# A change to a kernel

A Trainium2 kernel in raw Bass. Each change is traced through the code before it is run; then its result is given, and at the end why.

## The inputs

From the reference program:

~~~python
kernel_name = 'mk_gnn_preln_d4_gnn_r8_570dd1'
~~~

The reference program's inputs, by name, type and shape:

~~~text
x: float32 [6250, 64]
src: int32 [206250]
dst: int32 [206250]
edge_attr_32: float32 [206250, 32]
edge_attr_64: float32 [206250, 64]
L0_gnn_beta: float32 [1]
L1_gnn_eps: float32 [1]
L1_gnn_W1: float32 [64, 128]
L1_gnn_b1: float32 [128]
L1_gnn_gamma1: float32 [128]
L1_gnn_beta1: float32 [128]
L1_gnn_W2: float32 [128, 64]
L1_gnn_b2: float32 [64]
L1_gnn_gamma2: float32 [64]
L1_gnn_beta2: float32 [64]
L2_gnn_W_e: float32 [160, 64]
L2_gnn_b_e: float32 [64]
L2_gnn_W_v: float32 [128, 64]
L2_gnn_b_v: float32 [64]
~~~

## The kernel

This version passes the check below. Parts that the changes do not touch are left out, as marked.

~~~python
import numpy as np
import concourse.bass as bass
from concourse import mybir
from contextlib import ExitStack
F32 = mybir.dt.float32
I32 = mybir.dt.int32
I16 = mybir.dt.int16
ALU = mybir.AluOpType
ACT = mybir.ActivationFunctionType
AX = mybir.AxisListType
N, E, D = 6250, 206250, 64
D_EDGE = 32
P = 128
NT = -(-N // P)
NPAD = P * NT
# ... lines 16 to 21 stand in the diff
NO_NODE = 16384
MAX_PASSES = N // W + 1
BIG = 1.0e30
LN_EPS = BN_EPS = 1e-5
ROW0 = D + 2
# ... lines 27 to 33 stand in the diff
    with ctx:
        def sb(name, shape, dt=F32):
            return ctx.enter_context(nc.sbuf_tensor(name, shape, dt))
        def ps(name, shape):
            return ctx.enter_context(nc.psum_tensor(name, shape, F32))
        def sem(name):
            return ctx.enter_context(nc.semaphore(name))
        def dram(name, shape, dt=F32):
            return nc.dram_tensor(name, shape, dt, kind="Internal").ap()
        h0_rows = dram("h0_rows", (NPAD, ROW0))
        h_rows = [dram(f"h_rows{i}", (NPAD, D)) for i in range(3)]
        win_rows = [dram(f"win_rows{i}", (NROWS, D)) for i in range(2)]
# ... lines 46 to 52 stand in the diff
        arena = sb("arena", [P, NT * ST0])
        state = arena[:, :].rearrange("p (t f) -> p t f", f=ST0)
        cat = arena[:, 0:NT * 2 * D].rearrange("p (t f) -> p t f", f=2 * D)
        y1t = arena[:, 0:NPAD]
        hT = sb("hT", [P, NPAD])
        ident = sb("ident", [P, P])
        ones = sb("ones", [P, P])
        col = sb("col", [P, 8, NT])
        w1_sb = sb("w1_sb", [D, 2 * D])
        w2_sb = sb("w2_sb", [2 * D, D])
        wsd_sb = sb("wsd_sb", [D + 1, 2 * D])
        wv_sb = sb("wv_sb", [2 * D, D])
        bv_sb = sb("bv_sb", [P, D])
        par = sb("par", [P, 8])
# ... lines 67 to 73 stand in the diff
        base = sb("base", [1, C], I32)
# ... lines 75 to 82 stand in the diff
        lhs = sb("lhs", [W + D_EDGE, 2, EC])
        off_window = sb("off_window", [W, 2, EC])
# ... lines 85 to 94 stand in the diff
        ps_a = ps("ps_a", [P, 512])
        ps_b = ps("ps_b", [P, 512])
        banks = [ps_t[:, 4 * i:4 * i + 4, :].rearrange("p a b -> p (a b)") for i in range(4)]
        def iota_rows():
            return iota_row[:, 1, :].rearrange("p (o w) -> p o w", o=1).to_broadcast([P, G, W])
        def per_edge(a):
            return a.rearrange("p (g o) -> p g o", o=1).to_broadcast([P, G, W])
        def per_node(a):
            return a.rearrange("p (t o) -> p t o", o=1).to_broadcast([P, NT, D])
        def node_rows(table, width):
            return table[0:NPAD, 0:width].rearrange("(p t) f -> p t f", t=NT)
        s_load = sem("s_load")
        s_vec = sem("s_vec")
        s_act = sem("s_act")
        s_pool = sem("s_pool")
# ... lines 110 to 116 stand in the diff
            counts[which.name] = counts.get(which.name, 0) + by
            return counts.get(which.name, 0)
        def at(which):
            return counts.get(which.name, 0)
        def link(eng, ins):
            eng.wait_ge(s_vec, bump(s_vec, ins))
        with nc.Block() as block:
            @block.sync
            def _(sp):
                def load(dst, src):
                    bump(s_load, sp.dma_start(dst, src), 16)
                load(x[:, :, :], x_in.rearrange("(p t) f -> p t f", t=NT))
                load(src_sb[:, :], src_c)
                load(arena[:, 0:T].bitcast(I32), dst_c)
                load(hT[0:C, 0:EC].bitcast(I32), dst_r)
                with nc.allow_non_contiguous_dma("a value per partition"):
                    load(par[:, 0:1], b1.rearrange("(p o) -> p o", o=1))
                    load(par[:, 1:2], gamma1.rearrange("(p o) -> p o", o=1))
                    load(par[:, 2:3], beta1.rearrange("(p o) -> p o", o=1))
                    load(par[0:D, 3:4], b2.rearrange("(p o) -> p o", o=1))
                    load(par[0:D, 4:5], gamma2.rearrange("(p o) -> p o", o=1))
                    load(par[0:D, 5:6], beta2.rearrange("(p o) -> p o", o=1))
                    load(par[:, 6:7], beta.rearrange("(p o) -> p o", o=1).to_broadcast([P, 1]))
                    load(par[:, 7:8], eps.rearrange("(p o) -> p o", o=1).to_broadcast([P, 1]))
# ... lines 141 to 143 left out
                load(wsd_sb[0:D, D:2 * D], w_e[D + D_EDGE:2 * D + D_EDGE, :])
                load(wsd_sb[D:D + 1, D:2 * D], b_e.rearrange("(o f) -> o f", o=1))
                for j in range(2):
                    load(win[W:W + D_EDGE, j, :], w_e[D:D + D_EDGE, :])
                load(wv_sb[:, :], w_v)
                load(bv_sb[:, :], b_v.rearrange("(o f) -> o f", o=1).to_broadcast([P, D]))
            @block.gpsimd
            def _(pool):
                pool.memset(ident[:, :], 0.0).then_inc(s_pool, 1)
                pool.wait_ge(s_pool, 1)
                pool.affine_select(out=ident[:, :], in_=ident[:, :], compare_op=ALU.not_equal, fill=1.0,
                                   base=0, pattern=[[-1, P]], channel_multiplier=1).then_inc(s_pool, 1)
                pool.iota(iota_row[:, 0, :], pattern=[[1, W]], base=0, channel_multiplier=0,
                          allow_small_or_imprecise_dtypes=True).then_inc(s_pool, 1)
                pool.iota(iota_col[:, 0:1], pattern=[[0, 1]], base=0, channel_multiplier=1,
                          allow_small_or_imprecise_dtypes=True).then_inc(s_pool, 1)
                pool.wait_ge(s_pool, 4)
            @block.vector
# ... lines 162 to 168 stand in the diff
            @block.vector
            def _(dve):
                dst, dstf, real = hT[0:C, 0:EC].bitcast(I32), hT[0:C, 2048:2048 + EC], hT[0:C, 4096:4096 + EC]
                link(dve, dve.tensor_copy(dstf, dst))
                link(dve, dve.tensor_reduce(stat[0:C, 0:1], dstf, AX.X, ALU.min))
                link(dve, dve.tensor_scalar(real, dstf, float(N), None, ALU.is_lt))
                link(dve, dve.tensor_tensor(real, dstf, real, ALU.mult))
                link(dve, dve.tensor_reduce(stat[0:C, 2:3], real, AX.X, ALU.max))
                link(dve, dve.tensor_tensor(stat[0:C, 1:2], stat[0:C, 2:3], stat[0:C, 0:1], ALU.subtract))
                counts["spans known"] = at(s_vec)
                link(dve, dve.tensor_scalar(rel16[0:C, :], dstf, stat[0:C, 0:1], None, ALU.subtract))
                counts["rows relative"] = at(s_vec)
                dve.wait_ge(s_spans, 16)
                link(dve, dve.tensor_copy(base0[0:1, :], spans[0:1, :, 0]))
                link(dve, dve.tensor_reduce(stat[0:1, 4:5], spans[0:1, :, 1], AX.X, ALU.max))
# ... lines 184 to 186 left out
                link(dve, dve.tensor_scalar(passes[0:1, 1:2], passes[0:1, 0:1], 1.0, None, ALU.add))
                link(dve, dve.tensor_copy(dcol[:, 0:T], arena[:, 0:T].bitcast(I32)))
                link(dve, dve.tensor_tensor(
                    dcol[:, 0:T].rearrange("p (c g) -> p c g", g=G),
                    dcol[:, 0:T].rearrange("p (c g) -> p c g", g=G),
                    spans[:, :, 0:1].to_broadcast([P, C, G]), ALU.subtract))
            @block.sync
            def _(sp):
                sp.wait_ge(s_vec, counts["spans known"])
                sp.dma_start(span_d, stat[0:C, 0:2]).then_inc(s_store, 16)
                sp.wait_ge(s_store, 16)
                sp.dma_start(spans[:, :, :], span_d.rearrange("(o c) f -> o c f", o=1)
# ... lines 199 to 207 stand in the diff
                link(dve, dve.memset(arena[:, :], 0.0))
                link(dve, dve.memset(state[:, :, S_MAX:S_MAX + 1], -BIG))
                counts["zeroed"] = at(s_vec)
            @block.sync
            def _(sp):
                sp.wait_ge(s_vec, counts["zeroed"])
                bump(s_store, sp.dma_start(node_rows(state0, ST0), state), 16)
                bump(s_store, sp.dma_start(state0[NPAD:NROWS, :], state[:, 0, :]), 16)
                for table in sums + win_rows:
                    bump(s_store, sp.dma_start(node_rows(table, D), tmp[:, :, :]), 16)
                    bump(s_store, sp.dma_start(table[NPAD:NROWS, :], tmp[:, 0, :]), 16)
                sp.wait_ge(s_store, at(s_store))
        def layernorm_relu():
            mean, var = col[:, 0, :], col[:, 1, :]
            with nc.Block() as block:
                @block.vector
                def _(dve):
                    link(dve, dve.tensor_reduce(mean, x[:, :, :], AX.X, ALU.add))
                    link(dve, dve.tensor_scalar(mean, mean, 1.0 / D, None, ALU.mult))
                    link(dve, dve.tensor_tensor(h[:, :, :], x[:, :, :], per_node(mean), ALU.subtract))
                    link(dve, dve.tensor_tensor(tmp[:, :, :], h[:, :, :], h[:, :, :], ALU.mult))
                    link(dve, dve.tensor_reduce(var, tmp[:, :, :], AX.X, ALU.add))
                    link(dve, dve.tensor_scalar(var, var, 1.0 / D, LN_EPS, ALU.mult, ALU.add))
                    counts["variance"] = at(s_vec)
# ... lines 232 to 236 left out
                def _(act):
                    act.wait_ge(s_vec, counts["variance"])
                    bump(s_act, act.activation(var, var, ACT.Sqrt))
        def transpose_nodes(rows, width, to):
            first, done = at(s_pe), at(s_vec)
            by_node = to.rearrange("f (p t) -> f t p", t=NT)
            starts = list(range(0, NT, 4))
            with nc.Block() as block:
                @block.tensor
                def _(pe):
                    for n, t0 in enumerate(starts):
                        if n >= 2:
                            pe.wait_ge(s_vec, done + n - 1)
                        for t in range(t0, min(t0 + 4, NT)):
                            last = pe.transpose(banks[n % 2][0:width, (t - t0) * P:(t - t0 + 1) * P],
# ... lines 252 to 262 left out
        def project(weights, rows_in, to, bias, gamma, shift, width, stats):
            pe0, act0 = at(s_pe), at(s_act)
            mv, scale = bna[0:width, 0:2], bna[0:width, 2:3]
# ... lines 266 to 290 left out
            with nc.Block() as block:
                @block.vector
                def _(dve):
                    dve.wait_ge(s_act, at(s_act) + 1)
                    link(dve, dve.reciprocal(scale, scale))
                    link(dve, dve.tensor_tensor(scale, scale, gamma, ALU.mult))
                    link(dve, dve.tensor_tensor(bna[0:width, 3:4], mv[:, 0:1], scale, ALU.mult))
                    link(dve, dve.tensor_tensor(bna[0:width, 4:5], shift, bna[0:width, 3:4], ALU.subtract))
                    counts["affine"] = at(s_vec)
                @block.scalar
                def _(act):
                    bump(s_act, act.activation(scale, scale, ACT.Sqrt))
                    act.wait_ge(s_vec, counts["affine"])
                    bump(s_act, act.activation(to, to, ACT.Relu, scale=scale, bias=bna[0:width, 4:5]))
                    act.wait_ge(s_act, at(s_act))
        def store_rows(pairs):
            with nc.Block() as block:
                @block.sync
                def _(sp):
                    for table, rows in pairs:
                        bump(s_store, sp.dma_start(table, rows), 16)
                    sp.wait_ge(s_store, at(s_store))
        def load_rows(rows, table):
            with nc.Block() as block:
                @block.sync
                def _(sp):
# ... lines 317 to 326 stand in the diff
        def start_counts(eng, *names):
            for name in names:
                eng.sem_inc(e[name], START[name])
        def start_windows():
            with nc.Block() as block:
                @block.vector
                def _(dve):
                    bump(s_vec, dve.tensor_copy(base[:, :], base0[:, :]))
                    bump(s_vec, dve.tensor_copy(iota_row[:, 1, :], iota_row[:, 0, :]))
                    link(dve, dve.tensor_copy(iota_col[:, 1:2], iota_col[:, 0:1]))
        def next_windows():
            with nc.Block() as block:
                @block.vector
                def _(dve):
                    dve.tensor_scalar(base[:, :], base[:, :], float(W), float(N), ALU.add, ALU.min)
                    dve.tensor_scalar(iota_row[:, 1, :], iota_row[:, 1, :], float(W), None, ALU.add)
                    dve.tensor_scalar(iota_col[:, 1:2], iota_col[:, 1:2], float(W), None, ALU.add)
        def over_windows(one_pass):
            start_windows()
            n = nc.values_load(passes[0:1, 1:2], min_val=1, max_val=MAX_PASSES)
# ... lines 347 to 364 stand in the diff
                    for t in range(G):
                        pool.indirect_dma_start(
# ... lines 367 to 524 stand in the diff
        def sum_pass(table, total):
            with nc.Block() as block:
                @block.gpsimd
                def _(pool):
                    gather_chunks(pool, table, D)
# ... lines 530 to 553 stand in the diff
                            dve.tensor_tensor(st_out[:, 0:D], st_in[:, 0:D], ps_a[0:W, 0:D],
# ... lines 555 to 563 stand in the diff
            act.dma_start(st_in[:, 0:D], rows).then_inc(e["state"], 16)
            act.wait_ge(e["merged"], done("merged", k))
            act.dma_start(rows, st_out[:, 0:D]).then_inc(e["stored"], 16)
            act.wait_ge(e["stored"], k * 16 + 16)
        def message_pass():
            with nc.Block() as block:
                @block.gpsimd
                def _(pool):
# ... lines 572 to 622 stand in the diff
                            dve.tensor_tensor(weighted[:, :, :], g[:, j, :, 0:D], ps_x[:, 0:G, :],
                                              ALU.add).then_inc(e["score"], 1)
                            dve.wait_ge(e["state"], k * 16 + 16)
                            dve.wait_ge(e["summed"], done("summed", k))
                            dve.tensor_tensor(st_out[:, 0:D], st_in[:, 0:D], ps_a[0:W, 0:D],
# ... lines 628 to 636 stand in the diff
                            act.activation(weighted[:, :, :], weighted[:, :, :], ACT.Relu
                                           ).then_inc(e["p"], 1)
                            act.wait_ge(e["merged"], done("merged", k))
                            act.dma_start(rows, st_out[:, 0:D]).then_inc(e["stored"], 16)
                            act.wait_ge(e["stored"], k * 16 + 16)
        layernorm_relu()
        norm, inv = col[:, 0, :], col[:, 1, :]
        with nc.Block() as block:
            @block.vector
            def _(dve):
                link(dve, dve.tensor_tensor(tmp[:, :, :], h[:, :, :], h[:, :, :], ALU.mult))
                link(dve, dve.tensor_reduce(norm, tmp[:, :, :], AX.X, ALU.add))
                counts["squares"] = at(s_vec)
                link(dve, dve.tensor_copy(state[:, :, 0:D], h[:, :, :]))
                link(dve, dve.memset(state[:, :, D:D + 1], 1.0))
# ... lines 652 to 654 left out
                link(dve, dve.tensor_copy(state[:, :, D + 1:D + 2], col[:, 1, :].rearrange("p (t o) -> p t o", o=1)))
                link(dve, dve.tensor_tensor(tmp[:, :, :], h[:, :, :], per_node(inv), ALU.mult))
            @block.scalar
            def _(act):
                act.wait_ge(s_vec, counts["squares"])
                bump(s_act, act.activation(norm, norm, ACT.Sqrt))
        store_rows([(node_rows(h0_rows, ROW0), state[:, :, 0:ROW0]), (node_rows(win_rows[0], D), tmp[:, :, :])])
# ... lines 662 to 688 left out
        with nc.Block() as block:
# ... lines 690 to 693 left out
            def _(pe):
                for n, t0 in enumerate(starts):
                    if n >= 2:
                        pe.wait_ge(s_vec, vec0 + n - 1)
                    for t in range(t0, min(t0 + 8, NT)):
                        last = pe.transpose(banks[n % 2][:, (t - t0) * D:(t - t0 + 1) * D], by_node[:, t, :],
# ... lines 700 to 712 left out
        with nc.Block() as block:
# ... lines 714 to 718 left out
            def _(pe):
                pe.wait_ge(s_vec, vec0 + 1)
                for n, t0 in enumerate(starts):
                    if n >= 2:
                        pe.wait_ge(s_vec, vec0 + n)
                    for t in range(t0, min(t0 + 4, NT)):
                        last = pe.matmul(banks[n % 2][:, (t - t0) * P:(t - t0 + 1) * P], hT_nodes[:, t, :],
# ... lines 726 to 745 left out
        with nc.Block() as block:
# ... lines 747 to 750 left out
            def _(pe):
                for n, t0 in enumerate(starts):
                    if n >= 2:
                        pe.wait_ge(s_vec, vec0 + n - 1)
                    for t in range(t0, min(t0 + 8, NT)):
                        last = pe.matmul(banks[n % 2][:, (t - t0) * D:(t - t0 + 1) * D], cat_nodes[:, t, :],
# ... lines 757 to 772 left out
        with nc.Block() as block:
# ... lines 774 to 778 left out
            def _(sp):
                sp.wait_ge(s_vec, counts["x"])
                bump(s_store, sp.dma_start(out.rearrange("(p t) f -> p t f", t=NT), x[:, :, :]), 16)
                sp.wait_ge(s_store, at(s_store))
# ... lines 783 to 793 left out
def lay_out(inputs):
# ... lines 795 to 798 left out
    dst = edges(a["dst"].astype(np.int32), NO_NODE)
# ... lines 800 to 812 left out
~~~

## The check

Each version is built for the chip and then run in the instruction-level simulator with its race detector on. The run must end, and the outputs must be finite and agree with the reference within bounds. A version can fail by a data race, a semaphore race, a deadlock, NaN or inf, wrong values, a read of memory that it has not written, or a refusal by the build. The simulator fills memory that was never written with NaN and refuses most reads of bytes that still belong to an earlier tile.

## Change 1, to the kernel above

~~~diff
--- before.py
+++ after.py
@@ -16,6 +16,8 @@
 NROWS = NPAD + P
 G = 14
 C = -(-E // (P * G))
+NS = 4
+GROUPS = C // NS
 T = C * G
 EC = G * P
 W = 64
@@ -27,7 +29,7 @@
 ST0 = 2 * D + 3
 S_DEN, S_MAX, S_EA, S_DEG = D, D + 1, D + 2, 2 * D + 2
 NQ = -(-NPAD // 512)
-assert C % 2 == 0 and N + W <= NROWS
+assert C % NS == 0 and NS % 2 == 0 and N + W <= NROWS
 def gnn_layers(nc, x_in, src_c, dst_c, dst_r, ea32_t, ea64_c, beta, eps, w1, b1, gamma1, beta1,
                w2, b2, gamma2, beta2, w_e, b_e, w_v, b_v, out):
     ctx = ExitStack()
@@ -46,7 +48,7 @@
         state0 = dram("state0", (NROWS, ST0))
         sums = [dram(f"sums{i}", (NROWS, D)) for i in range(3)]
         span_d = dram("span_d", (C, 2))
-        rel_rows = dram("rel_rows", (C + 1, EC), I16)
+        rel_rows = dram("rel_rows", (C, EC), I16)
         x = sb("x", [P, NT, D])
         h = sb("h", [P, NT, D])
         tmp = sb("tmp", [P, NT, D])
@@ -67,7 +69,7 @@
         bn1 = sb("bn1", [P, NQ, 6])
         bna = sb("bna", [P, 8])
         src_sb = sb("src_sb", [P, T], I32)
-        dcol = sb("dcol", [P, T + G])
+        dcol = sb("dcol", [P, T])
         iota_row = sb("iota_row", [P, 2, W])
         iota_col = sb("iota_col", [P, 2])
         base0 = sb("base0", [1, C], I32)
@@ -75,8 +77,8 @@
         spans = sb("spans", [P, C, 2])
         stat = sb("stat", [P, 8])
         passes = sb("passes", [1, 2], I32)
-        idx = sb("idx", [P, 2, G], I32)
-        g = sb("g", [P, 2, G, ROW0])
+        idx = sb("idx", [P, NS, G], I32)
+        g = sb("g", [P, NS, G, ROW0])
         onehot = sb("onehot", [P, 2, G, W])
         weighted = sb("weighted", [P, G, W])
         product = sb("product", [P, G, W])
@@ -85,10 +87,10 @@
         drow = sb("drow", [W, 2, EC], I16)
         ea = sb("ea", [P, 2, G, D + 1])
         win = sb("win", [W + D_EDGE, 2, D])
-        sc = sb("sc", [P, 4, G])
+        sc = sb("sc", [P, 2, 4, G])
         st_in = sb("st_in", [W, ST0])
         st_out = sb("st_out", [W, ST0])
-        mrg = sb("mrg", [W, 8])
+        mrg = sb("mrg", [W, 2, 8])
         rel16 = weighted[:, :, :].rearrange("p g w -> p (g w)").bitcast(I16)[:, 0:EC]
         ps_x = ps("ps_x", [P, 16, W])
         ps_t = ps("ps_t", [P, 16, P])
@@ -110,7 +112,6 @@
         s_pe = sem("s_pe")
         s_store = sem("s_store")
         s_spans = sem("s_spans")
-        d_step = sem("d_step")
         counts = {}
         def bump(which, ins, by=1):
             ins.then_inc(which, by)
@@ -162,7 +163,6 @@
             def _(dve):
                 dve.memset(ea[:, :, :, D:D + 1], 1.0)
                 dve.memset(wsd_sb[D:D + 1, 0:D], 0.0)
-                dve.memset(dcol[:, T:T + G], float(NO_NODE))
                 link(dve, dve.memset(tmp[:, :, :], 0.0))
                 dve.wait_ge(s_load, at(s_load))
         with nc.Block() as block:
@@ -199,9 +199,8 @@
                              .to_broadcast([P, C, 2])).then_inc(s_spans, 16)
                 sp.wait_ge(s_vec, counts["rows relative"])
                 sp.dma_start(rel_rows[0:C, :], rel16[0:C, :]).then_inc(s_store, 16)
-                sp.dma_start(rel_rows[C:C + 1, :], rel16[0:1, :]).then_inc(s_store, 16)
-                sp.wait_ge(s_store, 48)
-                counts[s_store.name] = 48
+                sp.wait_ge(s_store, 32)
+                counts[s_store.name] = 32
         with nc.Block() as block:
             @block.vector
             def _(dve):
@@ -317,10 +316,10 @@
                     bump(s_load, sp.dma_start(rows, table), 16)
                     sp.wait_ge(s_load, at(s_load))
         e = {name: sem("e_" + name) for name in (
-            "idx", "gathering", "reducing", "loading", "product", "columns", "rows0", "rows1", "rel0", "rel1", "attr0", "attr1", "win0", "win1", "hot", "dst",
+            "idx", "gathering", "reducing", "loading", "product", "columns", "dot", "new_top", "scaled", "spreading", "rows0", "rows1", "rows2", "rows3", "rel0", "rel1", "attr0", "attr1", "win0", "win1", "hot", "dst",
             "score", "spread", "top", "topped", "lowered", "p", "weighted", "summed", "attr_summed",
             "state", "pair", "scales", "merged", "stored")}
-        START = {"hot": 2, "dst": 2, "summed": 2, "attr_summed": 2,
+        START = {"hot": 2, "dst": 2, "summed": 4, "attr_summed": 2, "topped": 2,
                  "lowered": 1, "merged": 1, "top": 1, "score": 1, "product": 1}
         def done(name, k):
             return k + 1 + START.get(name, 0)
@@ -347,18 +346,16 @@
             with nc.Fori(0, n):
                 nc.gpsimd.dma_reset()
                 nc.all_engine_barrier()
-                for s in [*e.values(), d_step]:
+                for s in e.values():
                     nc.sync.sem_clear(s)
                 nc.all_engine_barrier()
                 one_pass()
                 next_windows()
-        def chunks(eng):
-            return eng.Fori(0, C // 2)
         def gather_chunks(pool, table, width):
-            with pool.Fori(0, C // 2) as i:
-                for j in range(2):
-                    k = i * 2 + j
-                    pool.wait_ge(e["summed"], done("summed", k - 2))
+            with pool.Fori(0, GROUPS) as i:
+                for j in range(NS):
+                    k = i * NS + j
+                    pool.wait_ge(e["summed"], done("summed", k - NS))
                     pool.tensor_copy(idx[:, j, :], src_sb[:, bass.ds(k * G, G)]).then_inc(e["idx"], 1)
                     pool.wait_ge(e["idx"], k + 1)
                     pool.sem_inc(e["gathering"], 1)
@@ -367,158 +364,178 @@
                             g[:, j, t, 0:width], None, table,
                             bass.IndirectOffsetOnAxis(ap=idx[:, j, t:t + 1], axis=0)
                         ).then_inc(e[f"rows{j}"], 16)
-            for j in range(2):
-                pool.wait_ge(e[f"rows{j}"], C // 2 * G * 16)
+            for j in range(NS):
+                pool.wait_ge(e[f"rows{j}"], GROUPS * G * 16)
         def window_of(eng, k):
             return eng.value_load(base[0:1, bass.ds(k, 1)], min_val=0, max_val=N)
         def attention_pass():
+            def loads(i, j):
+                return i * (NS * 8) + j // 2 * 16 + 16
+            def over_chunks(eng, step):
+                with eng.Fori(0, GROUPS - 1) as i:
+                    for j in range(NS):
+                        step(i, j, True)
+                for j in range(NS):
+                    step(GROUPS - 1, j, j < NS - 1)
             with nc.Block() as block:
                 @block.gpsimd
                 def _(pool):
                     gather_chunks(pool, h0_rows, ROW0)
                 @block.sync
                 def _(sp):
-                    def load_rel(k, j):
-                        sp.dma_start(drow[:, j, :], rel_rows[bass.ds(k, 1), :]
-                                     .to_broadcast([W, EC])).then_inc(e[f"rel{j}"], 16)
-                    with sp.Fori(0, C // 2) as i:
-                        for j in range(2):
-                            k = i * 2 + j
+                    with sp.Fori(0, GROUPS) as i:
+                        for j in range(NS):
+                            k, s = i * NS + j, j % 2
                             window = window_of(sp, k)
                             sp.wait_ge(e["hot"], done("hot", k - 2))
                             sp.sem_inc(e["loading"], 1)
-                            load_rel(k, j)
+                            sp.dma_start(drow[:, s, :], rel_rows[bass.ds(k, 1), :]
+                                         .to_broadcast([W, EC])).then_inc(e[f"rel{s}"], 16)
                             sp.wait_ge(e["dst"], done("dst", k - 2))
                             sp.sem_inc(e["loading"], 1)
-                            sp.dma_start(win[0:W, j, :], win_rows[0][bass.ds(window, W), :]
-                                         ).then_inc(e[f"win{j}"], 16)
+                            sp.dma_start(win[0:W, s, :], win_rows[0][bass.ds(window, W), :]
+                                         ).then_inc(e[f"win{s}"], 16)
                             sp.wait_ge(e["attr_summed"], done("attr_summed", k - 2))
                             sp.sem_inc(e["loading"], 1)
-                            sp.dma_start(ea[:, j, :, 0:D], ea64_c[bass.ds(k, 1), :, :, :]
-                                         .rearrange("o p g f -> (o p) g f")).then_inc(e[f"attr{j}"], 16)
-                    sp.wait_ge(e["hot"], done("hot", C - 2))
-                    load_rel(C, 0)
+                            sp.dma_start(ea[:, s, :, 0:D], ea64_c[bass.ds(k, 1), :, :, :]
+                                         .rearrange("o p g f -> (o p) g f")).then_inc(e[f"attr{s}"], 16)
                 @block.tensor
                 def _(pe):
-                    start_counts(pe, "dst", "summed", "attr_summed")
-                    def spread_rows(k, j, loaded):
+                    start_counts(pe, "dst", "summed", "attr_summed", "topped")
+                    def spread_rows(i, j):
+                        k, s = i * NS + j, j % 2
                         pe.wait_ge(e["hot"], done("hot", k))
-                        pe.wait_ge(e[f"win{j}"], loaded)
+                        pe.wait_ge(e[f"win{s}"], loads(i, j))
                         pe.wait_ge(e["product"], done("product", k - 1))
                         for t in range(G):
-                            last = pe.matmul(ps_x[:, t, :], lhs[0:W, j, t * P:(t + 1) * P],
-                                             win[0:W, j, :], start=True, stop=True)
+                            last = pe.matmul(ps_x[:, t, :], lhs[0:W, s, t * P:(t + 1) * P],
+                                             win[0:W, s, :], start=True, stop=True)
                         last.then_inc(e["dst"], 1)
-                    def rest(k, j, attributes, ahead):
+                    def spread_scores(i, j):
+                        k, s = i * NS + j, j % 2
+                        pe.wait_ge(e["top"], done("top", k - 1))
                         pe.wait_ge(e["score"], done("score", k))
-                        pe.wait_ge(e["top"], done("top", k - 1))
+                        pe.sem_inc(e["spreading"], 1)
                         for t in range(G):
-                            last = pe.transpose(ps_t[0:W, t, :], sc[:, 0, t:t + 1].to_broadcast([P, W]),
+                            last = pe.transpose(ps_t[0:W, t, :], sc[:, s, 0, t:t + 1].to_broadcast([P, W]),
                                                 ident[:, :])
                         last.then_inc(e["spread"], 1)
-                        if ahead is not None:
-                            spread_rows(k + 1, 1 - j, ahead)
+                    def step(i, j, more):
+                        k, s = i * NS + j, j % 2
+                        if more:
+                            spread_rows(i + (j + 1) // NS, (j + 1) % NS)
                         pe.wait_ge(e["top"], done("top", k))
                         for t in range(G):
-                            last = pe.matmul(ps_a[:, P + t:P + t + 1], lhs[0:W, j, t * P:(t + 1) * P],
-                                             mrg[:, 0:1], start=True, stop=True)
+                            last = pe.matmul(ps_a[:, P + t:P + t + 1], lhs[0:W, s, t * P:(t + 1) * P],
+                                             mrg[:, s, 0:1], start=True, stop=True)
                         last.then_inc(e["topped"], 1)
                         pe.wait_ge(e["columns"], k + 1)
-                        pe.wait_ge(e[f"attr{j}"], attributes)
+                        pe.wait_ge(e[f"attr{s}"], loads(i, j))
                         pe.wait_ge(e["merged"], done("merged", k - 1))
                         for t in range(G):
-                            last = pe.matmul(ps_b[0:W, 0:D + 1], onehot[:, j, t, :], ea[:, j, t, :],
+                            last = pe.matmul(ps_b[0:W, 0:D + 1], onehot[:, s, t, :], ea[:, s, t, :],
                                              start=(t == 0), stop=(t == G - 1))
                         last.then_inc(e["attr_summed"], 1)
+                        if more:
+                            spread_scores(i + (j + 1) // NS, (j + 1) % NS)
                         pe.wait_ge(e["weighted"], k + 1)
                         for t in range(G):
                             last = pe.matmul(ps_a[0:W, 0:D + 1], weighted[:, t, :], g[:, j, t, 0:D + 1],
                                              start=(t == 0), stop=(t == G - 1))
                         last.then_inc(e["summed"], 1)
-                    spread_rows(0, 0, 16)
-                    with pe.Fori(0, C // 2 - 1) as i:
-                        rest(i * 2, 0, i * 16 + 16, i * 16 + 16)
-                        rest(i * 2 + 1, 1, i * 16 + 16, i * 16 + 32)
-                    rest(C - 2, 0, C // 2 * 16, C // 2 * 16)
-                    rest(C - 1, 1, C // 2 * 16, None)
+                    spread_rows(0, 0)
+                    spread_scores(0, 0)
+                    over_chunks(pe, step)
                 @block.vector
                 def _(dve):
                     start_counts(dve, "hot", "lowered", "merged", "top", "score", "product")
-                    def one_hots(k, j, loaded):
-                        dve.wait_ge(e["summed"], done("summed", k - 2))
+                    def one_hots(i, j):
+                        k, s = i * NS + j, j % 2
+                        dve.wait_ge(e["topped"], done("topped", k - 2))
+                        dve.wait_ge(e[f"rel{s}"], loads(i, j))
+                        dve.tensor_scalar(lhs[0:W, s, :], drow[:, s, :], iota_col[0:W, 1:2], None,
+                                          ALU.is_equal)
+                        dve.tensor_scalar(off_window[:, s, :], drow[:, s, :], iota_col[0:W, 1:2], -BIG,
+                                          ALU.not_equal, ALU.mult).then_inc(e["hot"], 1)
+                    def scores(i, j):
+                        k, s = i * NS + j, j % 2
+                        dve.wait_ge(e[f"rows{j}"], i * (16 * G) + 16 * G)
+                        dve.wait_ge(e["dst"], done("dst", k))
+                        dve.tensor_tensor(product[:, :, :], g[:, j, :, 0:D], ps_x[:, 0:G, :],
+                                          ALU.mult).then_inc(e["product"], 1)
+                        dve.wait_ge(e["product"], done("product", k))
+                        dve.tensor_reduce(sc[:, s, 1, :], product[:, :, :], AX.X, ALU.add
+                                          ).then_inc(e["dot"], 1)
+                        dve.wait_ge(e["dot"], k + 1)
+                        dve.scalar_tensor_tensor(sc[:, s, 0, :], sc[:, s, 1, :], par[:, 6:7],
+                                                 g[:, j, :, D + 1], ALU.mult, ALU.mult
+                                                 ).then_inc(e["score"], 1)
+                    def maxima(i, j):
+                        k, s = i * NS + j, j % 2
+                        dve.wait_ge(e["spread"], k + 1)
+                        dve.sem_inc(e["reducing"], 1)
+                        dve.tensor_tensor_reduce(
+                            out=off_window[:, s, :].rearrange("w (g p) -> w g p", p=P),
+                            in0=ps_t[0:W, 0:G, :],
+                            in1=off_window[:, s, :].rearrange("w (g p) -> w g p", p=P),
+                            scale=1.0, scalar=-BIG, op0=ALU.add, op1=ALU.max,
+                            accum_out=mrg[:, s, 0:1]).then_inc(e["top"], 1)
+                    def step(i, j, more):
+                        k, s = i * NS + j, j % 2
+                        i1, j1 = i + (j + 1) // NS, (j + 1) % NS
                         dve.wait_ge(e["attr_summed"], done("attr_summed", k - 2))
-                        dve.wait_ge(e[f"rel{j}"], loaded)
-                        dve.tensor_scalar(lhs[0:W, j, :], drow[:, j, :], iota_col[0:W, 1:2], None,
-                                          ALU.is_equal)
-                        dve.tensor_scalar(off_window[:, j, :], drow[:, j, :], iota_col[0:W, 1:2], -BIG,
-                                          ALU.not_equal, ALU.mult).then_inc(e["hot"], 1)
-                    def columns(k, j):
-                        dve.tensor_tensor(onehot[:, j, :, :], per_edge(dcol[:, bass.ds(k * G, G)]),
+                        dve.tensor_tensor(onehot[:, s, :, :], per_edge(dcol[:, bass.ds(k * G, G)]),
                                           iota_rows(), ALU.is_equal).then_inc(e["columns"], 1)
-                    one_hots(0, 0, 16)
-                    columns(0, 0)
-                    with dve.Fori(0, C // 2) as i:
-                        for j in range(2):
-                            k = i * 2 + j
-                            dve.wait_ge(e[f"rows{j}"], i * (16 * G) + 16 * G)
-                            dve.wait_ge(e["dst"], done("dst", k))
-                            dve.tensor_tensor(product[:, :, :], g[:, j, :, 0:D], ps_x[:, 0:G, :],
-                                              ALU.mult).then_inc(e["product"], 1)
-                            dve.wait_ge(e["product"], done("product", k))
-                            dve.tensor_reduce(sc[:, 1, :], product[:, :, :], AX.X, ALU.add
-                                              ).then_inc(d_step, 1)
-                            dve.wait_ge(d_step, k * 3 + 1)
-                            dve.scalar_tensor_tensor(sc[:, 0, :], sc[:, 1, :], par[:, 6:7], g[:, j, :, D + 1],
-                                                     ALU.mult, ALU.mult).then_inc(e["score"], 1)
-                            one_hots(k + 1, 1 - j, i * 16 + 16 * (1 + j))
-                            dve.wait_ge(e["spread"], k + 1)
-                            dve.sem_inc(e["reducing"], 1)
-                            dve.tensor_tensor_reduce(
-                                out=off_window[:, j, :].rearrange("w (g p) -> w g p", p=P),
-                                in0=ps_t[0:W, 0:G, :],
-                                in1=off_window[:, j, :].rearrange("w (g p) -> w g p", p=P),
-                                scale=1.0, scalar=-BIG, op0=ALU.add, op1=ALU.max,
-                                accum_out=mrg[:, 0:1]).then_inc(e["top"], 1)
-                            dve.wait_ge(e["state"], k * 16 + 16)
-                            dve.wait_ge(e["top"], done("top", k))
-                            dve.tensor_tensor(mrg[:, 1:2], mrg[:, 0:1], st_in[:, S_MAX:S_MAX + 1],
-                                              ALU.max).then_inc(d_step, 1)
-                            dve.wait_ge(d_step, k * 3 + 2)
-                            dve.tensor_tensor(mrg[:, 2:3], st_in[:, S_MAX:S_MAX + 1], mrg[:, 1:2],
-                                              ALU.subtract)
-                            dve.tensor_tensor(mrg[:, 3:4], mrg[:, 0:1], mrg[:, 1:2],
-                                              ALU.subtract).then_inc(e["pair"], 1)
-                            columns(k + 1, 1 - j)
-                            dve.wait_ge(e["topped"], k + 1)
-                            dve.tensor_tensor(sc[:, 2, :], sc[:, 0, :], ps_a[:, P:P + G],
-                                              ALU.subtract).then_inc(e["lowered"], 1)
-                            dve.wait_ge(e["p"], k + 1)
-                            dve.tensor_tensor(weighted[:, :, :], onehot[:, j, :, :], per_edge(sc[:, 3, :]),
-                                              ALU.mult).then_inc(e["weighted"], 1)
-                            dve.wait_ge(e["scales"], k + 1)
-                            dve.tensor_scalar(st_out[:, 0:D + 1], st_in[:, 0:D + 1], mrg[:, 4:5], None,
-                                              ALU.mult).then_inc(d_step, 1)
-                            dve.tensor_copy(st_out[:, S_MAX:S_MAX + 1], mrg[:, 1:2])
-                            dve.wait_ge(e["attr_summed"], done("attr_summed", k))
-                            dve.tensor_tensor(st_out[:, S_EA:ST0], st_in[:, S_EA:ST0],
-                                              ps_b[0:W, 0:D + 1], ALU.add)
-                            dve.wait_ge(e["summed"], done("summed", k))
-                            dve.wait_ge(d_step, k * 3 + 3)
-                            dve.scalar_tensor_tensor(st_out[:, 0:D + 1], ps_a[0:W, 0:D + 1], mrg[:, 5:6],
-                                                     st_out[:, 0:D + 1], ALU.mult, ALU.add
-                                                     ).then_inc(e["merged"], 1)
+                        dve.wait_ge(e["state"], k * 16 + 16)
+                        dve.wait_ge(e["top"], done("top", k))
+                        dve.tensor_tensor(mrg[:, s, 1:2], mrg[:, s, 0:1], st_in[:, S_MAX:S_MAX + 1],
+                                          ALU.max).then_inc(e["new_top"], 1)
+                        dve.wait_ge(e["new_top"], k + 1)
+                        dve.tensor_tensor(mrg[:, s, 2:3], st_in[:, S_MAX:S_MAX + 1], mrg[:, s, 1:2],
+                                          ALU.subtract)
+                        dve.tensor_tensor(mrg[:, s, 3:4], mrg[:, s, 0:1], mrg[:, s, 1:2],
+                                          ALU.subtract).then_inc(e["pair"], 1)
+                        dve.wait_ge(e["topped"], done("topped", k))
+                        dve.tensor_tensor(sc[:, s, 2, :], sc[:, s, 0, :], ps_a[:, P:P + G],
+                                          ALU.subtract).then_inc(e["lowered"], 1)
+                        if more:
+                            scores(i1, j1)
+                        dve.wait_ge(e["summed"], done("summed", k - 1))
+                        dve.wait_ge(e["p"], k + 1)
+                        dve.tensor_tensor(weighted[:, :, :], onehot[:, s, :, :], per_edge(sc[:, s, 3, :]),
+                                          ALU.mult).then_inc(e["weighted"], 1)
+                        if more:
+                            maxima(i1, j1)
+                        if more and not (type(i) is int and j == NS - 2):
+                            one_hots(i + (j + 2) // NS, (j + 2) % NS)
+                        dve.wait_ge(e["scales"], k + 1)
+                        dve.tensor_scalar(st_out[:, 0:D + 1], st_in[:, 0:D + 1], mrg[:, s, 4:5], None,
+                                          ALU.mult).then_inc(e["scaled"], 1)
+                        dve.tensor_copy(st_out[:, S_MAX:S_MAX + 1], mrg[:, s, 1:2])
+                        dve.wait_ge(e["attr_summed"], done("attr_summed", k))
+                        dve.tensor_tensor(st_out[:, S_EA:ST0], st_in[:, S_EA:ST0],
+                                          ps_b[0:W, 0:D + 1], ALU.add)
+                        dve.wait_ge(e["summed"], done("summed", k))
+                        dve.wait_ge(e["scaled"], k + 1)
+                        dve.scalar_tensor_tensor(st_out[:, 0:D + 1], ps_a[0:W, 0:D + 1], mrg[:, s, 5:6],
+                                                 st_out[:, 0:D + 1], ALU.mult, ALU.add
+                                                 ).then_inc(e["merged"], 1)
+                    one_hots(0, 0)
+                    one_hots(0, 1)
+                    scores(0, 0)
+                    maxima(0, 0)
+                    over_chunks(dve, step)
                 @block.scalar
                 def _(act):
-                    with act.Fori(0, C // 2) as i:
-                        for j in range(2):
-                            k = i * 2 + j
-                            window = window_of(act, k)
-                            rows = state0[bass.ds(window, W), :]
+                    with act.Fori(0, GROUPS) as i:
+                        for j in range(NS):
+                            k, s = i * NS + j, j % 2
+                            rows = state0[bass.ds(window_of(act, k), W), :]
                             act.dma_start(st_in[:, :], rows).then_inc(e["state"], 16)
                             act.wait_ge(e["pair"], k + 1)
-                            act.activation(mrg[:, 4:6], mrg[:, 2:4], ACT.Exp).then_inc(e["scales"], 1)
+                            act.activation(mrg[:, s, 4:6], mrg[:, s, 2:4], ACT.Exp).then_inc(e["scales"], 1)
                             act.wait_ge(e["lowered"], done("lowered", k))
-                            act.activation(sc[:, 3, :], sc[:, 2, :], ACT.Exp).then_inc(e["p"], 1)
+                            act.activation(sc[:, s, 3, :], sc[:, s, 2, :], ACT.Exp).then_inc(e["p"], 1)
                             act.wait_ge(e["merged"], done("merged", k))
                             act.dma_start(rows, st_out[:, :]).then_inc(e["stored"], 16)
                             act.wait_ge(e["stored"], k * 16 + 16)
@@ -530,24 +547,24 @@
                 @block.tensor
                 def _(pe):
                     start_counts(pe, "summed")
-                    with pe.Fori(0, C // 2) as i:
-                        for j in range(2):
-                            k = i * 2 + j
+                    with pe.Fori(0, GROUPS) as i:
+                        for j in range(NS):
+                            k = i * NS + j
                             pe.wait_ge(e["hot"], done("hot", k))
                             pe.wait_ge(e[f"rows{j}"], i * (16 * G) + 16 * G)
                             pe.wait_ge(e["merged"], done("merged", k - 1))
                             for t in range(G):
-                                last = pe.matmul(ps_a[0:W, 0:D], onehot[:, j, t, :], g[:, j, t, 0:D],
+                                last = pe.matmul(ps_a[0:W, 0:D], onehot[:, j % 2, t, :], g[:, j, t, 0:D],
                                                  start=(t == 0), stop=(t == G - 1))
                             last.then_inc(e["summed"], 1)
                 @block.vector
                 def _(dve):
                     start_counts(dve, "hot", "merged")
-                    with dve.Fori(0, C // 2) as i:
-                        for j in range(2):
-                            k = i * 2 + j
+                    with dve.Fori(0, GROUPS) as i:
+                        for j in range(NS):
+                            k = i * NS + j
                             dve.wait_ge(e["summed"], done("summed", k - 1))
-                            dve.tensor_tensor(onehot[:, j, :, :], per_edge(dcol[:, bass.ds(k * G, G)]),
+                            dve.tensor_tensor(onehot[:, j % 2, :, :], per_edge(dcol[:, bass.ds(k * G, G)]),
                                               iota_rows(), ALU.is_equal).then_inc(e["hot"], 1)
                             dve.wait_ge(e["state"], k * 16 + 16)
                             dve.wait_ge(e["summed"], done("summed", k))
@@ -555,9 +572,9 @@
                                               ALU.add).then_inc(e["merged"], 1)
                 @block.scalar
                 def _(act):
-                    with act.Fori(0, C // 2) as i:
-                        for j in range(2):
-                            k = i * 2 + j
+                    with act.Fori(0, GROUPS) as i:
+                        for j in range(NS):
+                            k = i * NS + j
                             add_window(act, total, k)
         def add_window(act, total, k):
             rows = total[bass.ds(window_of(act, k), W), :]
@@ -572,51 +589,51 @@
                     gather_chunks(pool, h_rows[1], D)
                 @block.sync
                 def _(sp):
-                    with sp.Fori(0, C // 2) as i:
-                        for j in range(2):
-                            k = i * 2 + j
+                    with sp.Fori(0, GROUPS) as i:
+                        for j in range(NS):
+                            k = i * NS + j
                             window = window_of(sp, k)
                             sp.wait_ge(e["hot"], done("hot", k - 2))
                             sp.sem_inc(e["loading"], 1)
-                            sp.dma_start(drow[:, j, :], rel_rows[bass.ds(k, 1), :]
-                                         .to_broadcast([W, EC])).then_inc(e[f"rel{j}"], 16)
+                            sp.dma_start(drow[:, j % 2, :], rel_rows[bass.ds(k, 1), :]
+                                         .to_broadcast([W, EC])).then_inc(e[f"rel{j % 2}"], 16)
                             sp.wait_ge(e["dst"], done("dst", k - 2))
                             sp.sem_inc(e["loading"], 1)
-                            sp.dma_start(lhs[W:W + D_EDGE, j, :], ea32_t[:, bass.ds(k * EC, EC)]
-                                         ).then_inc(e[f"attr{j}"], 16)
-                            sp.dma_start(win[0:W, j, :], win_rows[1][bass.ds(window, W), :]
-                                         ).then_inc(e[f"win{j}"], 16)
+                            sp.dma_start(lhs[W:W + D_EDGE, j % 2, :], ea32_t[:, bass.ds(k * EC, EC)]
+                                         ).then_inc(e[f"attr{j % 2}"], 16)
+                            sp.dma_start(win[0:W, j % 2, :], win_rows[1][bass.ds(window, W), :]
+                                         ).then_inc(e[f"win{j % 2}"], 16)
                 @block.tensor
                 def _(pe):
                     start_counts(pe, "dst", "summed")
-                    with pe.Fori(0, C // 2) as i:
-                        for j in range(2):
-                            k = i * 2 + j
+                    with pe.Fori(0, GROUPS) as i:
+                        for j in range(NS):
+                            k = i * NS + j
                             pe.wait_ge(e["hot"], done("hot", k))
-                            pe.wait_ge(e[f"attr{j}"], i * 16 + 16)
-                            pe.wait_ge(e[f"win{j}"], i * 16 + 16)
+                            pe.wait_ge(e[f"attr{j % 2}"], i * (NS * 8) + j // 2 * 16 + 16)
+                            pe.wait_ge(e[f"win{j % 2}"], i * (NS * 8) + j // 2 * 16 + 16)
                             pe.wait_ge(e["score"], done("score", k - 1))
                             for t in range(G):
-                                last = pe.matmul(ps_x[:, t, :], lhs[:, j, t * P:(t + 1) * P],
-                                                 win[:, j, :], start=True, stop=True)
+                                last = pe.matmul(ps_x[:, t, :], lhs[:, j % 2, t * P:(t + 1) * P],
+                                                 win[:, j % 2, :], start=True, stop=True)
                             last.then_inc(e["dst"], 1)
                             pe.wait_ge(e["p"], k + 1)
                             pe.wait_ge(e["merged"], done("merged", k - 1))
                             for t in range(G):
-                                last = pe.matmul(ps_a[0:W, 0:D], onehot[:, j, t, :], weighted[:, t, :],
+                                last = pe.matmul(ps_a[0:W, 0:D], onehot[:, j % 2, t, :], weighted[:, t, :],
                                                  start=(t == 0), stop=(t == G - 1))
                             last.then_inc(e["summed"], 1)
                 @block.vector
                 def _(dve):
                     start_counts(dve, "hot", "merged", "score")
-                    with dve.Fori(0, C // 2) as i:
-                        for j in range(2):
-                            k = i * 2 + j
+                    with dve.Fori(0, GROUPS) as i:
+                        for j in range(NS):
+                            k = i * NS + j
                             dve.wait_ge(e["summed"], done("summed", k - 1))
-                            dve.tensor_tensor(onehot[:, j, :, :], per_edge(dcol[:, bass.ds(k * G, G)]),
+                            dve.tensor_tensor(onehot[:, j % 2, :, :], per_edge(dcol[:, bass.ds(k * G, G)]),
                                               iota_rows(), ALU.is_equal)
-                            dve.wait_ge(e[f"rel{j}"], i * 16 + 16)
-                            dve.tensor_scalar(lhs[0:W, j, :], drow[:, j, :], iota_col[0:W, 1:2], None,
+                            dve.wait_ge(e[f"rel{j % 2}"], i * (NS * 8) + j // 2 * 16 + 16)
+                            dve.tensor_scalar(lhs[0:W, j % 2, :], drow[:, j % 2, :], iota_col[0:W, 1:2], None,
                                               ALU.is_equal).then_inc(e["hot"], 1)
                             dve.wait_ge(e[f"rows{j}"], i * (16 * G) + 16 * G)
                             dve.wait_ge(e["dst"], done("dst", k))
@@ -628,9 +645,9 @@
                                               ALU.add).then_inc(e["merged"], 1)
                 @block.scalar
                 def _(act):
-                    with act.Fori(0, C // 2) as i:
-                        for j in range(2):
-                            k = i * 2 + j
+                    with act.Fori(0, GROUPS) as i:
+                        for j in range(NS):
+                            k = i * NS + j
                             rows = sums[1][bass.ds(window_of(act, k), W), :]
                             act.dma_start(st_in[:, 0:D], rows).then_inc(e["state"], 16)
                             act.wait_ge(e["score"], done("score", k))
~~~

### Trace

1. Hunks in order.
- Constants: `NS = 4`, `GROUPS = C // NS`; the assert becomes `C % NS == 0`.
- `rel_rows` loses row C and `dcol` loses its last G columns; their memset and store go, and `s_store` 48 becomes 32.
- `idx` and `g` get 4 slots; `sc` and `mrg` get 2 slots.
- `d_step` is replaced by `dot`, `new_top`, `scaled`; `spreading`, `rows2`, `rows3` are new; START `summed` 2→4, `topped` 0→2.
- `gather_chunks`: 4 slots, waits on `summed(k - NS)`.
- `attention_pass`: SP, PE, DVE and ACT rescheduled with `loads` and `over_chunks`; touches `ps_x`, `ps_t`, `ps_a`, `ps_b`.
- `sum_pass`, `message_pass`: loops of 4, slots `j % 2`, new load counts.

2. Constants. C = ceil(206250/1792) = 116 (1792·115 = 206080), GROUPS = 29, the assert holds; N + W = 6314 ≤ 6400. `s_store`: `span_d` 16, then `rel_rows` 16, total 32. The highest rows read are `rel_rows[115]` and `dcol` up to 116·14 = T, both in range.

3. SBUF, bytes per partition. x, h, tmp 37632; arena 49·131·4 = 25676; hT 25088; src_sb and dcol 6496 each; g 4·14·66·4 = 14784 (was 7392); onehot 7168; weighted and product 7168; lhs and off_window 14336 each; drow 7168; ea 7280; constants and small tiles about 7500. The sum is near 181 KB, about 177 KiB, well below the roughly 208 KiB that the Trainium skill page "SBUF — State Buffer" gives as usable. Semaphores grow by five, to about 41.

4. Counts. `done("summed", k)` = k + 5 and is the value after chunk k, since `start_counts` adds 4. Gather: `summed(k-4)` = k + 1 ≤ 4 for k = 0..3, met by the start; k = 4 needs 5, the end of chunk 0, which is the last PE reader of slot 0. `loads(i, j)` = 32i + 16(j//2) + 16 = 16(k//2 + 1): k = 0,1 → 16; k = 2,3 → 32; k = 5 → 48; k = 115 → 896 + 32 = 928 = 58·16. The message pass uses the same formula. In the sum and message passes `summed(k-1)` at k = 0 is 4, met by the start.

5. Do the DVE readers of `g` finish before the regather? `scores(k)` reads `g[:, j]` and ends with `score`; PE waits on `score(k)` in `spread_scores` before the `summed(k)` matmuls, and Pool waits on `summed(k)`. The chain covers it.

6. Deadlock? PE prologue: `spread_rows(0,0)` needs hot ≥ 3 (start 2 plus `one_hots(0,0)`), win0 16, product ≥ 1. `one_hots(0,0)` needs topped ≥ `done(-2)` = 1, and `one_hots(0,1)` needs 2; the start is 2. `scores(0)` follows dst ≥ 3, `spread_scores(0)` follows score ≥ 2, `maxima(0)` follows spread ≥ 1.
Step k: PE `spread_rows(k+1)` needs `hot(k+1)`, made in DVE step k-1 ahead of its `summed(k-1)` wait, and `product(k)`, earlier still. `topped(k)` needs `top(k)` from step k-1. `attr_summed(k)` needs `columns` (head of DVE step k) and `merged(k-1)`. DVE `scores(k+1)` needs `dst(k+1)`, the first thing in PE step k. PE `spread_scores(k+1)` needs `score(k+1)`; DVE `maxima(k+1)` follows `weighted(k)` and needs that spread. `one_hots(k+2)` needs `rel`, for which SP needs `hot(k)` and, from its previous trip, `dst(k-1)` and `attr_summed(k-1)`. `win(k+1)` sits behind `attr_summed(k-2)` in SP order. All are earlier; no cycle forms.

7. The tail. In the last group i = 28 is a Python int: j = 0,1 call `one_hots` for 114, 115; j = 2 is skipped by `type(i) is int and j == NS - 2`; j = 3 has `more` false. Inside `Fori`, i is the loop value, so nothing is skipped. `one_hots` runs 2 + 112 + 2 = 116 times, matching SP's 116 loads. In the prologue only `one_hots`, `scores`, `maxima` are called with int 0.

8. PSUM banks.
- `ps_x`: PE writes k+1 after `product(k)`; DVE reads after `dst`.
- `ps_t`: PE writes k+1 after `top(k)`; DVE reads after `spread`.
- `ps_b`: PE writes after `merged(k-1)`, the last DVE instruction of the step that read it.
- `ps_a` is one bank holding both `topped` columns 128..141 and the sum 0..64. Does `topped(k)` collide with the DVE merge read of k-1? `topped(k)` waits only on `top(k)`, and `maxima(k)` now sits in DVE step k-1 before `dve.scalar_tensor_tensor(st_out[:, 0:D + 1], ps_a[0:W, 0:D + 1], ...)`.

9. Following that. PE order: `summed(k-1)` matmuls, `spread_rows(k+1)`, `pe.wait_ge(e["top"], done("top", k))`, then writes to `ps_a[:, P + t:P + t + 1]`; only after those comes `pe.wait_ge(e["merged"], done("merged", k - 1))`. For k = 1: `spread_rows(2)` waits on `hot(2)`, `win0` 32 and `product(1)`; `hot(2)` is raised in DVE step 0 before the merge of chunk 0; `win0` for chunk 2 hangs on `hot(0)` and `dst(0)`. `top(1)` is raised by `maxima(1)` in step 0, also before the merge. DVE's merge read waits on `summed(0)` and `scaled`, nothing from PE afterwards. So PE's writes into `ps_a` (128 partitions, columns 128..141) and DVE's read of `ps_a[0:64, 0:65]` are both released by `summed(0)` and nothing orders them. In the passing version `top(k)` was raised in DVE trip k, after `merged(k-1)` in DVE order; the change removed that edge. The Trainium skill page "PSUM — Partial Sum Buffer" states that two engines on one bank and quadrant collide even at disjoint columns. `ps_a` [P, 512] fp32 is exactly 2 KiB, one bank; quadrants 0 and 1 are shared. The bytes are disjoint and `start=True` clears only written-bits, so values in order stay right, but the bank access is unordered on every chunk from 1 on.

10. The other `ps_a` pairs. The `lowered(k)` read follows `topped(k)`; the `summed(k)` writes follow `weighted(k)`, later in DVE order than `lowered(k)`. `topped(k)` overwriting what `lowered(k-1)` read is covered through `top(k)`.

11. SBUF slots, briefly. `lhs` slot s: `one_hots(k+2)` waits `topped(k)`, PE's last read. `off_window`: rewritten by `one_hots(k+2)` after `wait top(k)` in step k. `onehot`: `attr_summed(k-2)` for PE, `summed(k-2)` waited in step k-1 for the DVE reader. `weighted`: `summed(k-1)` is waited. `sc[:, s, 0]` for k+1 is rewritten after `spread(k-1)` and `p(k-1)` were waited. `mrg[:, s, 0:1]` for k+1 follows `topped(k-1)` and `scales(k-1)`. `st_out` follows `state(k)`, which ACT issues after `stored(k-1)`.

12. Semaphore races. Each `rows{j}` batch is issued after `summed(k-4)`, which follows the previous waits on it; `rel`, `win`, `attr` loads follow `hot`, `dst`, `attr_summed` of k-2, raised after the waiter passed. No wait value can be met by a later transfer.

13. Weighing. Counts, space and liveness hold. The one fault is the unordered pair on `ps_a` from step 9: PE's `topped(k)` matmuls against DVE's merge read of chunk k-1, first at k = 1 of the first attention pass. It has no semaphore edge on any schedule. Since the columns are disjoint, a report depends on the bank being treated as the unit; the forecast is a data race by PSUM bank conflict, with a pass as the alternative.

Verdict before the run: it fails with a data race (chance of passing: 30 in 100).

### Result

The version failed with a data race.

~~~text
PsumBankConflict: PSUM bank conflict (core 0): PE WRITE(ps_a) and the earlier DVE READ(ps_a) both use PSUM bank 6, partitions 0-31, and nothing orders them: the earlier instruction is DVE instruction #65 and engine PE is only synchronized with DVE instructions through #61.
Prior Instruction I-1574 : DVE TensorScalarPtr wait:S[e_scaled]>=R[DVE_tmp_1512] out=[dt.float32@st_out_set:[[131, 64], [1, 65]]] in=[dt.float32@ps_a_set:[[512, 64], [1, 65]], dt.float32@mrg_set+5:[[16, 64], [1, 1]], dt.float32@st_out_set:[[131, 64], [1, 65]]] op0=AluOpType.mult reverse0=False op1=AluOpType.add reverse1=False apply_transpose=False is_tensor_scalar_addr=False is_scalar_tensor_tensor=True is_tensor_tensor_scan=False negate_second_output=False  update:S[e_merged]++1
Current Instruction I-946 :  PE Matmult wait:S[e_top]>=R[PE_tmp_891] out=[dt.float32@ps_a_set+128:[[512, 128], [1, 1]]] in=[dt.float32@mrg_set+8:[[16, 64], [1, 1]], dt.float32@lhs_set+1792:[[3584, 64], [1, 128]]] start_tensor_calc=True stop_tensor_calc=True tile_size=(64, 128) tile_position=(0, 0) 
~~~

## Trying a fix

Step 9 found this: I-946 is the `topped` matmul (`ps_a_set+128`, slot 1 by `mrg_set+8` and `lhs_set+1792`), I-1574 the preceding merge. PE must wait for `merged(k - 1)` before those matmuls. The PSUM tensors already fill all eight banks, so moving the columns is no alternative.

~~~diff
--- before.py
+++ after.py
@@ -426,4 +426,5 @@
                             spread_rows(i + (j + 1) // NS, (j + 1) % NS)
                         pe.wait_ge(e["top"], done("top", k))
+                        pe.wait_ge(e["merged"], done("merged", k - 1))
                         for t in range(G):
                             last = pe.matmul(ps_a[:, P + t:P + t + 1], lhs[0:W, s, t * P:(t + 1) * P],
@@ -432,5 +433,4 @@
                         pe.wait_ge(e["columns"], k + 1)
                         pe.wait_ge(e[f"attr{s}"], loads(i, j))
-                        pe.wait_ge(e["merged"], done("merged", k - 1))
                         for t in range(G):
                             last = pe.matmul(ps_b[0:W, 0:D + 1], onehot[:, s, t, :], ea[:, s, t, :],
~~~

The moved wait orders `ps_a` and still guards `ps_b`. At k = 0 it needs 1, the start count. The merge of k - 1 needs only `summed`, `attr_summed` and `spread(k)` from PE step k - 1, plus loads and ACT work that do not need `topped(k)`, so no cycle forms. `scores`, `maxima` and `one_hots` stay ahead as before. The remaining risk is another fault hidden behind this early report; a pass is likely. Chance of passing: 84 in 100.

The patched version passed the check.

The pass confirms that the moved wait orders both PSUM pairs without deadlock; it was not run on a chip. The fault is cured, at the cost of overlap between the `topped` matmuls and the previous merge. The forecast's "needs only" is false: `dst(k)` and `topped(k - 1)` are also needed. "no alternative" is too strong: the banks are full, but `ps_x` slots 14 and 15 are unused, and existing waits appear to order its bank (not run).

## Why change 1 failed

The deciding rule comes from the Trainium skill page "PSUM — Partial Sum Buffer": two engines on one bank and quadrant at the same time collide even at disjoint columns. Before the change, DVE's queue placed `top(k)` behind the merge of k-1, so PE's wait on `top` also covered that read. The page reports an error status and wrong data for colliding readers, so on a chip the kernel could end with that error and wrong values when the two overlap (not run).

The trace in hindsight. The forecast was right. Step 9 decided it and named the reported pair. The result settles step 13's doubt: the unit is the bank within a quadrant, not the bytes.

Step 4 holds on the last PE reader of slot 0, and its counts recount correctly (928 = 58·16). Step 11 holds, also in its tersest phrase: "`summed(k-2)` waited in step k-1 for the DVE reader". That reader of `onehot` is the `weighted(k-2)` multiply; the wait covers it because PE's `summed(k-2)` follows `weighted`.

Step 3 miscounts the small tiles, which add up to 9472 bytes, not about 7500; the sum is near 183 KB, about 179 KiB, and still fits. The printed semaphores number 43 (36 in `e` and 7 others), not about 41. The trace named no second fault, and the patched version showed none.

To carry over. When a software-pipelining change moves a semaphore increment earlier in an engine's queue, list the accesses that the old wait covered only by queue order. For PSUM, recheck every pair of accesses by two different engines per bank and quadrant, reads against reads and uses at disjoint columns of one tensor included.
